# A change to a kernel

A Trainium2 kernel in raw Bass. Each change is traced through the code before it is run; then its result is given, and at the end why.

## The inputs

From the reference program:

~~~python
kernel_name = 'mk_conv_seq_d4_conv_nchw512_2d55c5'
~~~

The reference program's inputs, by name, type and shape:

~~~text
x: float32 [2, 512, 32, 32]
L0_conv_bn1_g: float32 [512]
L0_conv_bn1_b: float32 [512]
L0_conv_bn2_g: float32 [512]
L0_conv_bn2_b: float32 [512]
L0_conv_qw: float32 [8, 64, 64]
L0_conv_kw: float32 [8, 64, 64]
L0_conv_vw: float32 [8, 64, 64]
L0_conv_out_w: float32 [512, 512]
L0_conv_out_b: float32 [512]
L0_conv_off_dw_w: float32 [64, 1, 6, 6]
L0_conv_off_dw_b: float32 [64]
L0_conv_off_pw_w: float32 [2, 64]
L0_conv_cpb_w1: float32 [2, 128]
L0_conv_cpb_b1: float32 [128]
L0_conv_cpb_w2: float32 [128, 128]
L0_conv_cpb_b2: float32 [128]
L0_conv_cpb_w3: float32 [128, 1]
L0_conv_cpb_b3: float32 [1]
L0_conv_mlp_w1: float32 [2048, 512]
L0_conv_mlp_b1: float32 [2048]
L0_conv_mlp_w2: float32 [512, 2048]
L0_conv_mlp_b2: float32 [512]
L1_conv_Wq: float32 [512, 512]
L1_conv_bq: float32 [512]
L1_conv_Wk: float32 [512, 512]
L1_conv_bk: float32 [512]
L1_conv_Wv: float32 [512, 512]
L1_conv_bv: float32 [512]
L1_conv_Wo: float32 [512, 512]
L1_conv_bo: float32 [512]
L1_conv_gamma: float32 [512]
L1_conv_beta: float32 [512]
L2_conv_wf: float32 [128, 512]
L2_conv_bf: float32 [128]
L2_conv_gf: float32 [128]
L2_conv_betaf: float32 [128]
L2_conv_mf: float32 [128]
L2_conv_vf: float32 [128]
L2_conv_wg: float32 [128, 512]
L2_conv_bg: float32 [128]
L2_conv_gg: float32 [128]
L2_conv_betag: float32 [128]
L2_conv_mg: float32 [128]
L2_conv_vg: float32 [128]
L2_conv_wh: float32 [128, 512]
L2_conv_bh: float32 [128]
L2_conv_wv: float32 [512, 128]
L2_conv_bv: float32 [512]
L3_conv_g_w: float32 [1, 512]
L3_conv_g_b: float32 [1]
L3_conv_theta_w: float32 [1, 512]
L3_conv_theta_b: float32 [1]
L3_conv_phi_w: float32 [1, 512]
L3_conv_phi_b: float32 [1]
L3_conv_W_w: float32 [512, 1]
L3_conv_W_b: float32 [512]
L3_conv_bn_gamma: float32 [512]
L3_conv_bn_beta: float32 [512]
L3_conv_bn_mean: float32 [512]
L3_conv_bn_var: float32 [512]
L3_conv_se1_w: float32 [32, 512]
L3_conv_se1_b: float32 [32]
L3_conv_se2_w: float32 [512, 32]
L3_conv_se2_b: float32 [512]
~~~

## The kernel

This version passes the check below. Parts that the changes do not touch are left out, as marked.

~~~python
from contextlib import ExitStack
import numpy as np
import concourse.bass as bass
from concourse import mybir
F32 = mybir.dt.float32
F32R = mybir.dt.float32r
F16 = mybir.dt.float16
BF16 = mybir.dt.bfloat16
I32 = mybir.dt.int32
ACT = mybir.ActivationFunctionType
ALU = mybir.AluOpType
AX = mybir.AxisListType
P = 128
B, C, H, W = 2, 512, 32, 32
HW = H * W
CC = C // P
BLK = CC * B
BANK = 512
NT = HW // BANK
PC = HW // P
# ... lines 21 to 35 left out
BG = B * HEADS
FH = 4 * C
FC = FH // P
MID = C // 4
# ... lines 40 to 70 left out
def flat(ap):
    n = ap.ndim - 1
    names = " ".join("abcdef"[:n])
    return ap.rearrange(f"p {names} -> p ({names})") if n > 1 else ap
def carver(*tensors):
    free = [[flat(t[:]), 0] for t in tensors]
    def room(shape):
        n = int(np.prod(shape[1:]))
        area = next(a for a in free if a[1] + n <= a[0].shape[-1])
        ap = area[0][0:shape[0], area[1]:area[1] + n]
        area[1] += n
        names = "abcdef"[:len(shape) - 1]
        if len(names) > 1:
            ap = ap.rearrange(f"p ({' '.join(names)}) -> p {' '.join(names)}", **dict(zip(names, shape[1:])))
        return ap
    return room
def place(nc, sb, name, shape, rounded_shape=None):
    at = -(-nc.sbuf_base // 32) * 32
# ... lines 89 to 92 left out
class Tables:
    COLS = W * J
    HALFC = COLS // 2
    CH = COLS // BANK
# ... lines 97 to 106 left out
    def load_y_rows(self, K, sp, to, bg):
        for q in range(self.CH):
            for m in range(3):
                at = 32 * q + 3 * m
# ... lines 111 to 115 left out
def split_norm(K, n, tmp, hi_done, lo_done):
# ... lines 117 to 120 left out
    def low(c, dve, step):
# ... lines 122 to 132 left out
    def sem(self, name):
        return self.ctx.enter_context(self.nc.semaphore(name))
    def v(self, name, i=0, n=1, p0=0, p1=P):
        o, _ = VCOL[name]
# ... lines 137 to 146 left out
def stage_front(K, sb, ps):
    nc = K.nc
    K.first_half = nc.sbuf_base
    K.XN = sb("XN", [P, CC, B, HW])
    K.XT = sb("XT", [P, B * PC, C])
    s1 = sb("s1", [P, CC])
    K.QW = QW = sb("QW", [P, CC, P])
    K.KW = KW = sb("KW", [P, CC, P])
    K.VW = VW = sb("VW", [P, CC, DH])
    K.QP = sb("q_phases", [P, BLK, DF, DF, HD, WD])
    qps = [ps(f"qps{i}", [P, BANK]) for i in range(4)]
    K.small = small = K.sem("small_loaded")
    x_in, zero = [K.sem(f"rows_loaded{i}") for i in range(BLK)], K.sem("front_zeroed")
    K.rows_in = x_in
    w_in, kw_in, s1_ready = K.sem("q_weights"), K.sem("kv_weights"), K.sem("s1_ready")
# ... lines 162 to 247 left out
def stage_samples(K, sb, ps):
# ... lines 249 to 268 left out
    scale, unscale, top, untop, mag, mag2, wys, b2t, low, w3abs, sgt, sgb, most = (cs[:, i:i + 1] for i in range(13))
# ... lines 270 to 290 left out
    with nc.Block() as block:
        @block.sync
        def _(sp):
# ... lines 294 to 302 left out
            for axis in range(2):
                for r in range(QT):
                    at = r * n_ax + axis * BG
# ... lines 306 to 310 left out
            for r in range(QT):
                at = r * n_ax + BG
# ... lines 313 to 321 left out
        def _(dve):
# ... lines 323 to 364 left out
            def weights_to_columns():
# ... lines 366 to 368 left out
                nc.vector.tensor_reduce(top, w2t, AX.X, ALU.max, apply_absolute_value=True).then_inc(cw, 1)
                dve.wait_ge(cw, 23)
                nc.vector.tensor_copy(w2p, top.to_broadcast([P, P])).then_inc(cw, 1)
            def columns_scaled():
                dve.wait_ge(w_mm, 2)
                nc.vector.tensor_reduce(most, wps[:, 3 * P:4 * P], AX.X, ALU.max).then_inc(cw, 1)
# ... lines 375 to 382 left out
                nc.vector.tensor_scalar(bl[:, :, 9:12], b2t.unsqueeze(2).to_broadcast([P, 4, 3]), 2.0 ** 13, None, ALU.mult).then_inc(cw, 1)
            def weight_halves():
# ... lines 385 to 388 left out
                nc.vector.tensor_tensor(K.W2L[:], wps[:, P:2 * P], K.W2H[:], ALU.subtract).then_inc(cw, 1)
            def y_weight_pieces():
                dve.wait_ge(w_mm, 4)
                v, n = wps[:, 2 * P:3 * P], 36
                for i in range(3):
# ... lines 394 to 396 left out
                    if i < 2:
                        nc.vector.tensor_tensor(part2[:], v, part1[:], ALU.subtract).then_inc(cw, 1)
# ... lines 399 to 401 left out
                    else:
                        nc.vector.scalar_tensor_tensor(K.WY2[:], part1[:], K.k("piece", i, 1), K.WY2[:], ALU.mult, ALU.add).then_inc(cw, 1)
# ... lines 404 to 406 left out
                for h in range(HALF):
                    nc.vector.tensor_copy(K.WYD[:, h], K.WY2[:, h * DH:(h + 1) * DH].unsqueeze(1).to_broadcast([P, HALF, DH])).then_inc(cw, 1)
# ... lines 409 to 412 left out
            nc.vector.tensor_copy(pwr[:], K.v("pw", 0, 2).unsqueeze(2).to_broadcast([P, 2, P])).then_inc(part, 1)
            dve.wait_ge(taps, len(TAPS))
            dve.wait_ge(part, len(V_TAPS))
            nc.vector.tensor_tensor(acc2[:], acc2[:], acc[:], ALU.add).then_inc(part, 1)
# ... lines 417 to 419 left out
            for axis, grid in enumerate(("pixel_x", "pixel_y")):
                nc.vector.scalar_tensor_tensor(GXY[:, axis], off[:, axis], OFF_SCALE * W / (HD - 1),
                                               K.k(grid).unsqueeze(1).to_broadcast([P, HALF * BLK, J]),
                                               ALU.mult, ALU.add).then_inc(crd, 1)
# ... lines 424 to 429 left out
            def table_low(job):
# ... lines 431 to 433 left out
                nc.vector.tensor_tensor(w[:, :, 0], vals[job % 2], w[:, :, 1], ALU.subtract).then_inc(T.words, 1)
# ... lines 435 to 438 left out
            nc.vector.scalar_tensor_tensor(nt2[:], nt[:], OFF_SCALE, K.k("grid_nt"), ALU.mult, ALU.add).then_inc(part, 1)
# ... lines 440 to 442 left out
            nc.vector.tensor_scalar(nt2[:], nt[:], -1.0, None, ALU.add).then_inc(part, 1)
            dve.wait_ge(part, ntd + 3)
            nc.vector.tensor_tensor(pos, K.k("grid_q").unsqueeze(2).to_broadcast([P, ROWQ, J]),
                                    nt2[:].unsqueeze(1).to_broadcast([P, ROWQ, J]), ALU.subtract).then_inc(tab, 1)
# ... lines 447 to 450 left out
            nc.vector.scalar_tensor_tensor(flat(pos), flat(sg), -1.0, flat(lg), ALU.add, ALU.mult).then_inc(tab, 1)
# ... lines 452 to 456 left out
            nc.vector.tensor_tensor(rest, pos, pieces[:, 0], ALU.subtract).then_inc(tab, 1)
# ... lines 458 to 462 left out
            nc.vector.tensor_tensor(rest, rest, pieces[:, 1], ALU.subtract).then_inc(tab, 1)
# ... lines 464 to 487 left out
        def _(act):
            def xt_from(g):
                act.wait_ge(xt_mm, g + 1)
                nc.scalar.activation(K.XT[:, g], xt_bank(g), ACT.Copy).then_inc(xt_act, 1)
            for n in range(len(TAPS)):
                if n >= 4:
                    act.wait_ge(taps, n - 3)
                nc.scalar.activation(diag[n % 4][:], K.k("ident"), ACT.Copy, scale=K.v("dw_w", TAPS[n])).then_inc(conv, 1)
# ... lines 496 to 503 left out
            nc.scalar.activation(gel[:], flat(acc2[:]), ACT.Gelu, bias=K.v("dw_b")).then_inc(gelu_tanh, 1)
# ... lines 505 to 518 left out
            def high(job):
# ... lines 520 to 525 left out
                else:
                    nc.scalar.activation(vals[job % 2], T.co[job % 2], ACT.Copy, scale=K.WY[:]).then_inc(T.val_done, 1)
                act.wait_ge(T.val_done, job + 1)
                w = hi_lo((T.x, T.y)[a][:, half * T.HALFC:(half + 1) * T.HALFC])
                nc.scalar.activation(w[:, :, 1], vals[job % 2], ACT.Copy, scale=BELOW).then_inc(T.hi_done, 1)
# ... lines 531 to 548 left out
        def _(pe):
# ... lines 550 to 586 left out
            nc.tensor.matmul(wps[:, 2 * P:3 * P], flat(bl[:]), K.k("ident"), start=False, stop=True).then_inc(w_mm, 1)
# ... lines 588 to 610 left out
def stage_bias(K, sb, ps):
    nc = K.nc
    CH = W * J // BANK
# ... lines 614 to 629 left out
    first, second = ([ps(f"l2_{name}_ps{i}", [P, BANK]) for i in range(CH)] for name in ("even", "odd"))
# ... lines 631 to 659 left out
    def fold(dve, i):
        dve.wait_ge(relu, 2 * CH * (i + 1))
        nc.vector.scalar_tensor_tensor(tops[i % 5], bots[i % 2][:], K.RHO[:], tops[i % 5], ALU.mult, ALU.add).then_inc(folded, 1)
# ... lines 663 to 682 left out
    K.last_rows_folded, K.last_rows_summed = last_rows_folded, last_rows_summed
    K.last_rows_copied, K.last_rows_stored = last_rows_copied, last_rows_stored
    room = carver(T.x, T.val, T.co[0])
    K.bias_in = K.rows_in[:4]
    K.summed = (l3, DBL)
    K.bias_slots = [room([P, HALF, PC, J]) for _ in range(4)]
    with nc.Block() as block:
# ... lines 690 to 721 left out
        def _(pe):
# ... lines 723 to 735 left out
            for i in range(DBL):
                bg, n = divmod(i, PER_BG)
                pe.wait_ge(h1, 2 * i + 1)
                for q in range(CH):
                    at = use_by_row(i, q)
                    if at >= CH:
                        pe.wait_ge(*freed[at - CH])
# ... lines 743 to 745 left out
                for q in range(CH):
                    y_term(bg, 2 * n, q, first[use_by_row(i, q) % CH]).then_inc(l2, 1)
# ... lines 748 to 758 left out
        def _(dve):
            def low(bg, job):
                dve.wait_ge(hi_done, JOBS * bg + job + 1)
                w = words_of(bg, job)
                nc.vector.tensor_tensor(w[:, :, 0], val, w[:, :, 1], ALU.subtract).then_inc(words, 1)
            for i in range(DBL):
# ... lines 765 to 772 left out
                for r in range(2):
# ... lines 774 to 776 left out
                    nc.vector.tensor_tensor(hw[i % 3][:, r].rearrange("p (m j) -> p m j", j=J), words_x,
                                            words_y[:, 2 * n + r].unsqueeze(1).to_broadcast([P, W, J]), ALU.max).then_inc(h1, 1)
# ... lines 779 to 785 left out
        def _(act):
            def value(bg, job):
# ... lines 788 to 793 left out
                else:
                    nc.scalar.activation(val, co, ACT.Copy, scale=K.WY[:]).then_inc(val_done, 1)
            def high(bg, job):
# ... lines 797 to 803 left out
                nc.scalar.activation(words_of(bg, job)[:, :, 1], val, ACT.Copy, scale=BELOW).then_inc(hi_done, 1)
# ... lines 805 to 827 left out
def stage_attention(K, sb, ps):
# ... lines 829 to 833 left out
    at = [room([P, HW]) for _ in range(2)]
# ... lines 835 to 837 left out
    sps = [ps(f"score_ps{i}", [P, PC, P]) for i in range(2)]
# ... lines 839 to 851 left out
    with nc.Block() as block:
        @block.sync
        def _(sp):
# ... lines 855 to 859 left out
            for g in range(len(bi), BLK):
# ... lines 861 to 870 left out
                sp.dma_start(K.X[:, c, b], K.dram["x"][b, c * P:(c + 1) * P, :]).then_inc(K.rows_in[BLK - 1], 16)
# ... lines 872 to 917 left out
        def _(dve):
            K.last_rows_folded(dve)
            for k in range(BLK + 1):
                if k < BLK:
# ... lines 922 to 925 left out
                    nc.vector.tensor_tensor(sc[k % 4], sps[k % 2][:].rearrange("p s (h j) -> p s h j", h=HALF),
                                            bi[k % len(bi)].rearrange("p h s j -> p s h j"), ALU.add).then_inc(added, 1)
# ... lines 928 to 930 left out
                    nc.vector.tensor_reduce(mx[:], rows(sc[k % 4]), AX.X, ALU.max).then_inc(peaked, 1)
                if k:
# ... lines 933 to 936 left out
                    nc.vector.tensor_reduce(sm[:], rows(sc[g % 4]), AX.X, ALU.add).then_inc(summed, 1)
# ... lines 938 to 943 left out
            nc.vector.tensor_tensor(K.ow_lo, OW, K.ow_hi.bitcast(F32), ALU.subtract).then_inc(K.ow_split, 1)
            dve.wait_ge(K.ao_high, 1)
            nc.vector.tensor_tensor(K.ao_lo(0), K.ao(0), K.ao_hi(0).bitcast(F32), ALU.subtract).then_inc(K.ao_low, 1)
        @block.gpsimd
        def _(pool):
            for k in range(BLK + 1):
                if k < BLK:
                    pool.wait_ge(peaked, k + 1)
                    nc.gpsimd.tensor_tensor(rows(sc[k % 4]), rows(sc[k % 4]), wide(mx), ALU.subtract).then_inc(shifted, 1)
# ... lines 953 to 959 left out
        def _(act):
            def merged(g):
                act.wait_ge(o_mm, g + 1)
                nc.scalar.activation(K.Q[:, UNITS[g]], out_ps(g), ACT.Copy).then_inc(o_out, 1)
            def columns(g):
# ... lines 965 to 967 left out
                nc.scalar.activation(at[g % 2], tps[:], ACT.Copy).then_inc(t_out, 1)
            K.last_rows_copied(act)
            for k in range(1, BLK + 1):
# ... lines 971 to 977 left out
                if k == 3:
                    act.wait_ge(ow_in, 16)
                    nc.scalar.activation(K.ow_hi, OW, ACT.Copy).then_inc(K.ow_split, 1)
            for g in range(BLK - 4, BLK):
                if g + 1 < BLK:
                    columns(g + 1)
                if g == LATE:
                    act.wait_ge(o_out, CC)
                    nc.scalar.activation(K.ao_hi(0), K.ao(0), ACT.Copy).then_inc(K.ao_high, 1)
                merged(g)
def stage_out_proj(K, sb, ps):
# ... lines 989 to 991 left out
    K.xh_done, K.xl_done, K.x_step = K.sem("xn2_hi_done"), K.sem("xn2_lo_done"), K.sem("xn2_step")
    x_high, x_low = split_norm(K, 0, ps("norm_ps", [P, BANK]), K.xh_done, K.xl_done)
    TILES = B * NT
    with nc.Block() as block:
# ... lines 996 to 1010 left out
        def _(dve):
# ... lines 1012 to 1015 left out
            for i in range(TILES * CC):
                n, o = divmod(i, CC)
                b, t = divmod(n, NT)
                if o == 0 and n + 1 < TILES:
                    dve.wait_ge(K.ao_high, n + 2)
                    nc.vector.tensor_tensor(K.ao_lo(n + 1), K.ao(n + 1), K.ao_hi(n + 1).bitcast(F32), ALU.subtract).then_inc(K.ao_low, 1)
                x = K.X[:, o, b, t * BANK:(t + 1) * BANK]
                dve.wait_ge(mm, i + 1)
                nc.vector.scalar_tensor_tensor(x, pp[i % 4][:], K.v("out_b", o), x, ALU.add, ALU.add).then_inc(out, 1)
                if n == 1:
                    x_low(o, dve, K.x_step)
                if i % 2 and i // 2 < W_FIRST:
                    f = i // 2
                    dve.wait_ge(wh_done, f + 1)
                    nc.vector.tensor_tensor(flat(K.w_lo[:, f]), flat(K.WR[:, f]), flat(K.w_hi[:, f]).bitcast(F32),
                                            ALU.subtract).then_inc(wl_done, 1)
        @block.scalar
        def _(act):
            def high(n):
                if n >= 2:
                    act.wait_ge(mm, CC * (n - 1))
                nc.scalar.activation(K.ao_hi(n), K.ao(n), ACT.Copy).then_inc(K.ao_high, 1)
            high(1)
            act.wait_ge(K.mlp_in, 16 * BLK)
            for f in range(W_FIRST):
                nc.scalar.activation(flat(K.w_hi[:, f]), flat(K.WR[:, f]), ACT.Copy).then_inc(wh_done, 1)
# ... lines 1042 to 1047 left out
def stage_mlp(K, sb, ps):
# ... lines 1049 to 1057 left out
    PAIRS = ((0, 0), (1, 0), (0, 1))
# ... lines 1059 to 1061 left out
    K.lin_w = [room([P, CC, C]) for _ in range(4)]
    K.lin_b = [flat(K.XNA[:])[:, i * C:(i + 1) * C] for i in range(2)]
    K.lin_in = K.sem("l1_w_loaded")
    with nc.Block() as block:
# ... lines 1066 to 1073 left out
        def _(pool):
            for f in range(W_FIRST, FC):
                hi, lo = (flat(w) for w in parts[f])
                nc.gpsimd.tensor_copy(hi, flat(K.WR[:, f])).then_inc(w_step, 1)
                pool.wait_ge(w_step, 2 * (f - W_FIRST) + 1)
                nc.gpsimd.tensor_tensor(lo, flat(K.WR[:, f]), hi.bitcast(F32), ALU.subtract).then_inc(w_step, 1)
# ... lines 1080 to 1123 left out
        def _(dve):
            def add(bt):
                b, t = divmod(bt, NT)
                dve.wait_ge(m2, (bt + 1) * FC)
                for o in range(CC):
                    x = K.X[:, o, b, t * BANK:(t + 1) * BANK]
                    nc.vector.scalar_tensor_tensor(x, pb[o][:], K.v("mlp_b2", o), x, ALU.add, ALU.add).then_inc(out, 1)
            for n in range(N):
# ... lines 1132 to 1134 left out
                nc.vector.tensor_tensor(lo, pa[n % 3][:], hi.bitcast(F32), ALU.subtract).then_inc(lo_done, 1)
                if f == 0 and bt:
                    add(bt - 1)
                if f in NORM and bt + 1 < B * NT:
                    split_norm(K, bt + 1, tmp, K.xh_done, K.xl_done)[1](f - NORM[0], dve, K.x_step)
            add(B * NT - 1)
def stage_linear(K, sb, ps):
# ... lines 1142 to 1145 left out
    room = carver(K.WR)
# ... lines 1147 to 1149 left out
    low = carver(K.w_lo)
    xp = [[low([P, CC, BANK]) for _ in range(2)] for _ in range(2)]
    tt = [low([P, CC, C]) for _ in range(2)]
    low([P, CC, C])
    aT = [sb("aT_hi", [P, CC, C], F32R), low([P, CC, C])]
    low, rest = carver(K.w_lo), carver(K.w_hi2)
    xt = [[low([P, PC, C]) for _ in range(B)], [rest([P, PC, C]) for _ in range(B)]]
    gram = [[low([P, CC, C]) for _ in range(B)], [aT[1], xp[0][0]]]
    wqp = [carver(K.w_hi2)([P, CC, C]), K.w_hi[:, 0:2].rearrange("p f a o -> p (f a) o")]
    wkp = [K.xn2[0][1], K.w_hi[:, 4:6].rearrange("p f a o -> p (f a) o")]
    xs, brow = sb("x_sums", [P, CC, B, 32]), sb("bias_row", [1, C])
# ... lines 1161 to 1164 left out
    Y = carver(K.Q)([P, CC, B, HW])
# ... lines 1166 to 1168 left out
    w_in, zero = K.lin_in, K.sem("mt_zeroed")
# ... lines 1170 to 1183 left out
    AT = {task: n for n, task in enumerate(ORDER)}
    PAIRS = ((0, 0), (1, 0), (0, 1))
# ... lines 1186 to 1196 left out
    xsum = flat(xs[:]).rearrange("p (c k) -> p c k", c=CC)[:, :, 0:33]
    def x_tile(tile):
        b, t = divmod(tile, NT)
        return K.X[:, :, b, t * BANK:(t + 1) * BANK]
    with nc.Block() as block:
        @block.sync
        def _(sp):
# ... lines 1204 to 1206 left out
            sp.dma_start(K.bhr[:], d["bh"].partition_broadcast(P)).then_inc(K.nl_in, 16)
# ... lines 1208 to 1213 left out
        def _(pe):
            pe.wait_ge(w_in, 96)
            for n, (kind, b, i) in enumerate(ORDER):
# ... lines 1217 to 1222 left out
                if kind == "turn":
                    for c in range(CC):
                        last = nc.tensor.transpose(out[:, c * P:(c + 1) * P], K.X[:, c, b, i * P:(i + 1) * P], K.k("ident"))
                elif kind == "gram":
                    need("turn", PC - 1)
                    for s in range(PC):
                        for k, (w, x) in enumerate(PAIRS):
# ... lines 1230 to 1236 left out
                elif kind == "row":
                    pe.wait_ge(summed, B + 3)
                    pe.wait_ge(wq_split, 2)
                    for c in range(CC):
                        for k, (w, x) in enumerate(PAIRS):
                            last = nc.tensor.matmul(out[0:33, :], xsp[w][:, c], wqp[x][:, c], start=(c == 0 and k == 0), stop=(c == CC - 1 and k == 2))
                elif kind == "times_q":
# ... lines 1244 to 1246 left out
                    for c in range(CC):
                        for k, (w, x) in enumerate(PAIRS):
                            last = nc.tensor.matmul(out[:], gram[w][b][:, c, i * P:(i + 1) * P], wqp[x][:, c],
                                                    start=(c == 0 and k == 0), stop=(c == CC - 1 and k == 2))
                elif kind == "m":
                    need("times_q", CC - 1)
                    emptied(pe, AT[("row", 0, 0)])
                    at = slice(32 * b, 32 * b + 1)
                    for o in range(CC):
                        part = slice(o * P, (o + 1) * P)
                        for c in range(CC):
                            nc.tensor.matmul(out[:, part], wv[:, c, part], gq[:, c, part], start=(c == 0), stop=False)
                        last = nc.tensor.matmul(out[:, part], bvr[at, part], wrow[at, part], start=False, stop=True)
# ... lines 1260 to 1262 left out
                elif kind == "times_k":
                    need("times_o", CC - 1)
                    pe.wait_ge(wk_split, 2)
                    for c in range(CC):
                        for k, (w, x) in enumerate(PAIRS):
                            last = nc.tensor.matmul(out[:], wkp[w][:, c, i * P:(i + 1) * P], aT[x][:, c],
                                                    start=(c == 0 and k == 0), stop=(c == CC - 1 and k == 2))
                elif kind == "bias_row":
                    need("times_o", CC - 1)
                    for c in range(CC):
                        for k, (w, x) in enumerate(PAIRS):
# ... lines 1274 to 1280 left out
                elif kind == "y":
# ... lines 1282 to 1285 left out
                    for c in range(CC):
                        for k, (w, x) in enumerate(PAIRS):
# ... lines 1288 to 1291 left out
        def _(dve):
            dve.wait_ge(zero, 1)
            nc.vector.memset(xs[:], 0.0).then_inc(summed, 1)
            dve.wait_ge(summed, 1)
            stats = 0
            for n, (kind, b, i) in enumerate(ORDER):
                src = bank[n % 8]
                if (kind, b, i) in (("gram", 0, 2), ("gram", 1, 1)):
                    nc.vector.tensor_reduce(xs[:, :, b, 0], K.X[:, :, b], AX.X, ALU.add).then_inc(summed, 1)
                if (kind, b, i) == ("gram", 1, 2):
                    dve.wait_ge(summed, B + 2)
                    nc.vector.tensor_tensor(xsp[1][:], xsum, xsp[0][:].bitcast(F32), ALU.subtract).then_inc(summed, 1)
                if (kind, b, i) == ("mirror", 0, 0):
                    dve.wait_ge(wq_split, 1)
                    nc.vector.tensor_tensor(wqp[1], wq, wqp[0].bitcast(F32), ALU.subtract).then_inc(wq_split, 1)
                if (kind, b, i) in TILE_AT:
                    tile = TILE_AT[(kind, b, i)]
                    dve.wait_ge(x_high, tile + 1)
                    nc.vector.tensor_tensor(xp[(tile + 1) % 2][1], x_tile(tile), xp[(tile + 1) % 2][0].bitcast(F32), ALU.subtract).then_inc(x_low, 1)
                if (kind, b, i) == ("gram", 0, 1):
                    dve.wait_ge(wk_split, 1)
                    nc.vector.tensor_tensor(bkp[1][:], K.v("bk", 0, CC), bkp[0][:].bitcast(F32), ALU.subtract)
                    nc.vector.tensor_tensor(wkp[1], wk, wkp[0].bitcast(F32), ALU.subtract).then_inc(wk_split, 1)
# ... lines 1315 to 1318 left out
                elif kind == "row":
                    nc.vector.scalar_tensor_tensor(wrow[:], bqr[0:33], float(HW), src[0:33, :], ALU.mult, ALU.add).then_inc(by_dve, 1)
                elif kind == "times_q":
                    dve.wait_ge(summed, 2 + b)
                    nc.vector.scalar_tensor_tensor(gq[:, i], bqr, xs[:, i, b, 0:1], src[:], ALU.mult, ALU.add).then_inc(by_dve, 1)
# ... lines 1324 to 1327 left out
                elif kind in SPLIT:
                    part = parts(kind, b, i)
                    dve.wait_ge(high, sum(k in SPLIT for k, _, _ in ORDER[:n + 1]))
                    nc.vector.tensor_tensor(part[1], src[:, i * P if kind == "gram" else 0:], part[0].bitcast(F32), ALU.subtract).then_inc(by_dve, 1)
                elif kind == "bias_row":
                    nc.vector.tensor_copy(brow[:], src[0:1, :]).then_inc(by_dve, 1)
                elif kind == "bias":
                    nc.vector.tensor_tensor(bb[:], src[:, 0:CC], K.v("bo", 0, CC), ALU.add).then_inc(by_dve, 1)
                elif kind == "y":
# ... lines 1337 to 1339 left out
                    nc.vector.scalar_tensor_tensor(part, src[:], bb[:, o:o + 1],
                                                   K.X[:, o, b, t * BANK:(t + 1) * BANK], ALU.add, ALU.add).then_inc(by_dve, 1)
# ... lines 1342 to 1345 left out
            for o in range(CC):
                nc.vector.bn_aggr(mv[:, o], flat(st[:, o])).then_inc(s_step, 1)
# ... lines 1348 to 1355 left out
            nc.vector.tensor_tensor(sh[:], K.v("beta", 0, CC), sh[:], ALU.subtract).then_inc(s_step, 1)
            dve.wait_ge(s_step, n + 4)
            for o, b in [(o, b) for o in range(2) for b in range(B)] + [(2, 0)]:
                nc.vector.tensor_scalar(K.X[:, o, b], Y[:, o, b], inv[:, o:o + 1], sh[:, o:o + 1], ALU.mult, ALU.add).then_inc(nrm, 1)
        @block.scalar
        def _(act):
            for n, (kind, b, i) in enumerate(ORDER):
                if (kind, b, i) in TILE_AT:
                    tile = TILE_AT[(kind, b, i)]
                    act.wait_ge(mm, AT[FREE[tile]] + 1)
                    nc.scalar.activation(xp[(tile + 1) % 2][0], x_tile(tile), ACT.Copy).then_inc(x_high, 1)
                if (kind, b, i) == ("gram", 1, 0):
                    act.wait_ge(mm, AT[("gram", 0, CC - 1)] + 1)
                    nc.scalar.activation(wqp[0], wq, ACT.Copy).then_inc(wq_split, 1)
                if (kind, b, i) == ("gram", 1, 2):
                    act.wait_ge(summed, B + 1)
                    nc.scalar.activation(xsp[0][:], xsum, ACT.Copy).then_inc(summed, 1)
                if (kind, b, i) == ("gram", 0, 0):
                    nc.scalar.activation(bkp[0][:], K.v("bk", 0, CC), ACT.Copy)
                    nc.scalar.activation(wkp[0], wk, ACT.Copy).then_inc(wk_split, 1)
                src = bank[n % 8][:]
                if kind in SPLIT:
                    act.wait_ge(mm, n + 1)
                    nc.scalar.activation(parts(kind, b, i)[0], src[:, i * P if kind == "gram" else 0:], ACT.Copy).then_inc(high, 1)
# ... lines 1380 to 1382 left out
            nc.scalar.activation(inv[:], mv[:, :, 1], ACT.Sqrt, bias=K.eps[:]).then_inc(sq, 1)
            act.wait_ge(s_step, N_ST + 4)
            for o, b in ((2, 1), (3, 0), (3, 1)):
                nc.scalar.activation(K.X[:, o, b], Y[:, o, b], ACT.Identity, bias=sh[:, o:o + 1], scale=inv[:, o:o + 1])
def stage_nonlocal(K, sb, ps):
    nc = K.nc
    wf, wg, wh = K.fgh_w
    wv, bhr = K.nl_wv, K.bhr
    room = carver(K.WR)
    room([P, 4 * B * HW])
# ... lines 1393 to 1398 stand in the diff
    K.sel_q, K.sel_k, K.sel_m, K.gw = room([P, B, P]), room([P, B, P]), room([P, B * NT, P]), room([P, CC, 32])
    eT = carver(K.Q)([P, PC, HW])
    sc, bi = sb("fg_sc", [P, 2]), sb("fg_bi", [P, 2])
    nm, sm, rs = sb("nmax", [P, B * PC]), sb("esum", [P, B * PC]), sb("erec", [P, B * PC])
    sps = [ps(f"fg_ps{i}", [P, HW]) for i in range(2)]
    tps = ps("eT_ps", [P, HW])
    zps = [ps(f"z_ps{i}", [P, BANK]) for i in range(2)]
    SC = float(MID) ** -0.5
    w_in, cf, cs = K.nl_in, K.sem("fg_coef"), K.sem("fg_sqrt")
    fg_mm, fg_out, fg_low, h_mm, h_out = K.sem("fg_mm"), K.sem("fg_out"), K.sem("fg_low"), K.sem("h_mm"), K.sem("h_out")
# ... lines 1409 to 1415 stand in the diff
        @block.gpsimd
        def _(pool):
            nc.gpsimd.memset(K.gw, 0.0).then_inc(sel, 1)
            nc.gpsimd.memset(K.sel_q, 0.0).then_inc(sel, 1)
            nc.gpsimd.memset(K.sel_k, 0.0).then_inc(sel, 1)
            pool.wait_ge(sel, 3)
            for b in range(B):
                q, k = (w[:, b].rearrange("p (t u r) -> p t u r", t=NT, u=2) for w in (K.sel_q, K.sel_k))
                for t in range(NT):
                    n = 32 * (NT * b + t)
                    nc.gpsimd.tensor_copy(q[:, t, :, 0:2], K.k("ident", n + 1, 1).unsqueeze(2).to_broadcast([P, 2, 2])).then_inc(sel, 1)
                    nc.gpsimd.tensor_copy(k[:, :, t, 0], K.k("ident", n + 2, 1).to_broadcast([P, NT])).then_inc(sel, 1)
                    nc.gpsimd.tensor_copy(k[:, :, t, 1], K.k("ident", 3, 1).to_broadcast([P, NT])).then_inc(sel, 1)
            for n in range(B * NT):
                nc.gpsimd.tensor_copy(K.sel_m[:, n], K.k("ident", 32 * n + 2, 1).to_broadcast([P, P])).then_inc(sel, 1)
            pool.wait_ge(sel, 3 + 4 * B * NT)
# ... lines 1432 to 1447 stand in the diff
                    b, s = divmod(4 * i + r, PC)
                    for c in range(CC):
# ... lines 1450 to 1455 stand in the diff
                b, s = divmod(n, PC)
                if n >= 2:
                    pe.wait_ge(exd, n - 1)
                for t in range(NT):
                    for k, (x, y) in enumerate(PAIRS):
                        last = nc.tensor.matmul(sps[n % 2][:, t * BANK:(t + 1) * BANK], fg[0][x][:, b, s * P:(s + 1) * P],
                                                fg[1][y][:, b, t * BANK:(t + 1) * BANK], start=(k == 0), stop=(k == 2))
                last.then_inc(s_mm, 1)
            def turn(n):
                pe.wait_ge(sts, 2 * n + 2)
# ... lines 1466 to 1470 left out
            def weigh(b):
                pe.wait_ge(t_out, PC * (b + 1))
                for t in range(NT):
                    if b:
                        pe.wait_ge(o_out, b * NT * CC - NT + t + 1)
                    for m in range(PC):
                        last = nc.tensor.matmul(zps[t][:], hT[:, b * PC + m], eT[:, m, t * BANK:(t + 1) * BANK],
                                                start=(m == 0), stop=(m == PC - 1))
                    last.then_inc(z_mm, 1)
                for i in range(NT * CC):
# ... lines 1481 to 1483 left out
                    if i >= 2:
                        pe.wait_ge(o_out, k - 1)
                    nc.tensor.matmul(zps[i % 2][:], wv[:, o * P:(o + 1) * P], z[:, t * BANK:(t + 1) * BANK],
                                     start=True, stop=True).then_inc(o_mm, 1)
            for k in range(STEPS):
                if k < B * PC:
                    scores(k)
                if k >= 2:
                    turn(k - 2)
                if k in TAIL:
# ... lines 1494 to 1499 stand in the diff
            nc.vector.tensor_tensor(K.bn_a[:], K.bn_t[:], K.v("bn_gamma", 0, CC), ALU.mult).then_inc(bn, 1)
            dve.wait_ge(bn, 2)
            nc.vector.tensor_tensor(K.bn_t[:], K.v("W_b", 0, CC), K.v("bn_mean", 0, CC), ALU.subtract).then_inc(bn, 1)
            dve.wait_ge(bn, 3)
            nc.vector.tensor_tensor(K.bn_t[:], K.bn_t[:], K.bn_a[:], ALU.mult).then_inc(bn, 1)
            dve.wait_ge(bn, 4)
            nc.vector.tensor_tensor(K.bn_t[:], K.bn_t[:], K.v("bn_beta", 0, CC), ALU.add).then_inc(bn, 1)
            nc.vector.tensor_tensor(K.bn_a[:], K.bn_a[:], K.v("W_w", 0, CC), ALU.mult).then_inc(bn, 1)
            dve.wait_ge(bn, 6)
            dve.wait_ge(cs, 1)
# ... lines 1510 to 1512 left out
            for k, (g, cb, be, me) in enumerate((("gf", "bf", "betaf", "mf"), ("gg", "bg", "betag", "mg"))):
                n = 1 + 4 * k
                col = slice(k, k + 1)
                nc.vector.tensor_tensor(sc[:, col], bi[:, col], K.v(g), ALU.mult).then_inc(cf, 1)
                dve.wait_ge(cf, n + 1)
                nc.vector.tensor_tensor(bi[:, col], K.v(cb), K.v(me), ALU.subtract).then_inc(cf, 1)
                dve.wait_ge(cf, n + 2)
                nc.vector.tensor_tensor(bi[:, col], bi[:, col], sc[:, col], ALU.mult).then_inc(cf, 1)
                dve.wait_ge(cf, n + 3)
                nc.vector.tensor_tensor(bi[:, col], bi[:, col], K.v(be), ALU.add).then_inc(cf, 1)
                dve.wait_ge(cf, n + 4)
            for i in range(NF):
# ... lines 1525 to 1535 stand in the diff
                dve.wait_ge(mxd, 2 * n + 1)
                nc.vector.tensor_scalar(nm[:, n:n + 1], rs[:, n:n + 1], -SC, None, ALU.mult).then_inc(mxd, 1)
            def norm(n):
                dve.wait_ge(exd, n + 1)
                nc.vector.reciprocal(rs[:, n:n + 1], sm[:, n:n + 1]).then_inc(sts, 1)
                dve.wait_ge(sts, 2 * n + 1)
                nc.vector.tensor_scalar(ex[n % 3], ex[n % 3], rs[:, n:n + 1], None, ALU.mult).then_inc(sts, 1)
            def project(b):
                for i in range(NT * CC):
                    t, o = divmod(i, CC)
                    x = K.X[:, o, b, t * BANK:(t + 1) * BANK]
                    dve.wait_ge(o_mm, b * NT * CC + i + 1)
                    nc.vector.scalar_tensor_tensor(x, zps[i % 2][:], K.v("bv2", o), x, ALU.add, ALU.add).then_inc(o_out, 1)
            for k in range(STEPS):
                if k < B * PC:
                    peak(k)
                if 1 <= k <= B * PC:
                    norm(k - 1)
                if k in TAIL:
                    project(TAIL[k])
        @block.scalar
        def _(act):
            act.wait_ge(K.eps_ready, 1)
# ... lines 1559 to 1564 stand in the diff
                act.wait_ge(fg_mm, i + 1)
                nc.scalar.activation(fg[k][0][:, b], sps[i % 2][:], ACT.Relu, bias=bi[:, k:k + 1], scale=sc[:, k:k + 1])
                nc.scalar.activation(sps[i % 2][:], sps[i % 2][:], ACT.Relu, bias=bi[:, k:k + 1], scale=sc[:, k:k + 1]).then_inc(fg_out, 1)
            def exps(n):
                act.wait_ge(mxd, 2 * n + 2)
                if n >= 3:
                    act.wait_ge(t_mm, n - 2)
                nc.scalar.activation(ex[n % 3], sps[n % 2][:], ACT.Exp, bias=nm[:, n:n + 1], scale=SC,
                                     accum_out=sm[:, n:n + 1]).then_inc(exd, 1)
            for k in range(STEPS):
                if k >= 2:
# ... lines 1576 to 1579 left out
                    nc.scalar.activation(eT[:, :, s * P:(s + 1) * P], tps[:].rearrange("p (m n) -> p m n", m=PC), ACT.Copy).then_inc(t_out, 1)
                if k < B * PC:
                    exps(k)
                if k in TAIL:
                    b = TAIL[k]
                    for t in range(NT):
                        if b:
                            act.wait_ge(o_mm, b * NT * CC)
                            for c in range(2 * t, 2 * t + 2):
                                act.wait_ge(o_out, NT * CC)
                                nc.scalar.activation(ex[c % 2], K.X[:, c, 0], ACT.Copy, accum_out=K.av[:, c, 0:1]).then_inc(mean, 1)
                                act.wait_ge(mean, c + 1)
                        act.wait_ge(z_mm, b * NT + t + 1)
                        nc.scalar.activation(z[:, t * BANK:(t + 1) * BANK], zps[t][:], ACT.Copy).then_inc(z_out, 1)
            for c in range(CC):
                act.wait_ge(o_out, (B - 1) * NT * CC + c + 1)
                act.wait_ge(mean, CC + c)
                nc.scalar.activation(ex[2][:, 0:BANK], K.X[:, c, B - 1, 0:BANK], ACT.Copy, accum_out=K.av[:, c, 1:2]).then_inc(mean, 1)
def stage_rank_one(K, sb, ps):
# ... lines 1599 to 1601 left out
    room = carver(K.WR)
# ... lines 1603 to 1610 left out
    out = carver(K.Q)([P, CC * B, HW])
# ... lines 1612 to 1631 left out
    with nc.Block() as block:
# ... lines 1633 to 1642 left out
        def _(pe):
            pe.wait_ge(w_pad, 1)
            for c in range(CC):
                for n in range(B * NT):
                    b, t = divmod(n, NT)
                    last = nc.tensor.matmul(gps[32 * n:32 * n + 32, :], gw[:, c], K.X[:, c, b, t * BANK:(t + 1) * BANK],
# ... lines 1649 to 1671 left out
            def arguments(r):
# ... lines 1673 to 1675 left out
                for t in range(NT):
# ... lines 1677 to 1684 left out
                    for u in range(2):
                        at = 32 * (2 * t + u)
                        last = nc.tensor.matmul(args[k % 3][:, u], keys[b][at:at + 32, jj * P:(jj + 1) * P], queries[b][at:at + 32, :],
                                                start=True, stop=True, tile_position=(at, 0))
                    last.then_inc(a_mm, 1)
            def weigh(r):
# ... lines 1691 to 1696 left out
                for t in range(NT):
                    k = NT * r + t
                    pe.wait_ge(ex, k + 1)
                    for u in range(2):
                        at, n = 32 * (2 * t + u), 32 * (NT * b + u)
                        last = nc.tensor.matmul(acc[b][at:at + 32, :], rows_t[:, jj, n:n + 32], e[k % EB][:, u],
                                                start=(jj == 0), stop=(jj == JJ - 1), tile_position=(0, at))
# ... lines 1704 to 1709 left out
            def replicate(b, t):
# ... lines 1711 to 1713 left out
                for r in range(JJ):
                    last = nc.tensor.matmul(y_ps(b, t)[:, r * P:(r + 1) * P], num[:, b, r, t:t + 1].to_broadcast([P, P]), K.k("ident"),
# ... lines 1716 to 1731 left out
        def _(dve):
            nc.vector.tensor_copy(gw[:, :, 0:3], K.v("gtp_w", 0, 3 * CC).rearrange("p (c k) -> p c k", k=3)).then_inc(w_pad, 1)
            dve.wait_ge(av_in, CC)
            nc.vector.tensor_tensor(av[:, :, 1], av[:, :, 1], K.av_b[:], ALU.add).then_inc(head, 1)
            nc.vector.tensor_tensor(rb[:], K.v("gtp_b"), K.k("rank", 2, 1), ALU.add).then_inc(head, 1)
            nc.vector.tensor_scalar(nb[:], K.v("se2_b", 0, CC), -1.0, None, ALU.mult).then_inc(head, 1)
            dve.wait_ge(head, 3)
            nc.vector.tensor_scalar(av[:], av[:], 1.0 / HW, None, ALU.mult).then_inc(av_d, 1)
            dve.wait_ge(g_out, 1)
            nc.vector.tensor_reduce(mm[:, 0:1], rows, AX.X, ALU.max).then_inc(ends, 1)
            nc.vector.tensor_reduce(mm[:, 1:2], rows, AX.X, ALU.min).then_inc(ends, 1)
            dve.wait_ge(p_mm, 1)
            by_end = pps.rearrange("p (b t k) -> p b k t", b=B, k=2)
            nc.vector.tensor_reduce(mx[:, :, 0], by_end[:, :, 0], AX.X, ALU.max).then_inc(ends, 1)
            nc.vector.tensor_reduce(mx[:, :, 1], by_end[:, :, 1], AX.X, ALU.min).then_inc(ends, 1)
            dve.wait_ge(ends, 4)
            nc.vector.tensor_scalar(mx[:], mx[:], K.k("rank", 0, 1), K.k("rank", 1, 1), ALU.mult, ALU.add).then_inc(ends, 1)
            dve.wait_ge(ends, 5)
            for b, q in enumerate((args[0][:, 0], gps[:])):
# ... lines 1751 to 1755 left out
            nc.vector.tensor_scalar(gate[:], gate[:], 1.0, None, ALU.add).then_inc(coef, 1)
# ... lines 1757 to 1759 left out
            nc.vector.tensor_tensor(ga[:], gate[:], K.bn_a[:].unsqueeze(2).to_broadcast([P, CC, B]), ALU.mult).then_inc(coef, 1)
            nc.vector.tensor_tensor(gd[:], gate[:], K.bn_t[:].unsqueeze(2).to_broadcast([P, CC, B]), ALU.mult).then_inc(coef, 1)
            dve.wait_ge(coef, 4)
            for b in range(B):
                for c in range(CC):
                    nc.vector.tensor_scalar(K.X[:, c, b], K.X[:, c, b], gd[:, c, b:b + 1], None, ALU.add).then_inc(xg, 1)
            def quotient(b):
                dve.wait_ge(c_mm, b + 1)
                v = turned[b][:].rearrange("p (r t u k) -> p r t k u", r=JJ, t=NT, u=2)
                nc.vector.tensor_reduce(den[:, b], v[:, :, :, 3], AX.X, ALU.add).then_inc(col, 1)
                nc.vector.tensor_reduce(num[:, b], v[:, :, :, 0], AX.X, ALU.add).then_inc(col, 1)
# ... lines 1771 to 1774 left out
            def outputs(b, t):
                dve.wait_ge(y_mm, NT * b + t + 1)
                dve.wait_ge(xg, CC * (b + 1))
                part = slice(t * BANK, (t + 1) * BANK)
                for c in range(CC):
                    nc.vector.scalar_tensor_tensor(out[:, CC * b + c, part], y_ps(b, t), ga[:, c, b:b + 1], K.X[:, c, b, part],
                                                   ALU.mult, ALU.add).then_inc(o_out, 1)
# ... lines 1782 to 1790 left out
        def _(act):
            for c in range(CC):
                if c:
                    act.wait_ge(av_in, c)
                nc.scalar.activation(scaled[1], K.X[:, c, B - 1, BANK:], ACT.Copy, accum_out=K.av_b[:, c:c + 1]).then_inc(av_in, 1)
# ... lines 1796 to 1801 left out
            nc.scalar.activation(keys[0], args[0][:, 1], ACT.Copy).then_inc(k_out, 1)
            act.wait_ge(t_mm, 1)
            nc.scalar.activation(rows_t, args[2][:, 0].rearrange("p (r n) -> p r n", r=JJ), ACT.Copy).then_inc(t_out, 1)
            act.wait_ge(qk_mm, 4)
            nc.scalar.activation(keys[1], args[2][:, 1], ACT.Copy).then_inc(k_out, 1)
# ... lines 1807 to 1816 left out
            nc.scalar.activation(sums[1], small[:], ACT.Copy).then_inc(s_out, 1)
def build(nc, dram):
    with ExitStack() as ctx:
        K = Kit(nc, ctx, dram)
        sb, _ = tensors(nc, ctx)
        K.vecs, K.consts = sb("vecs", [P, VN]), sb("consts_sb", [P, KN])
        K.eps = sb("eps", [P, 1])
        K.X = sb("X", [P, CC, B, HW])
        K.WX, K.WY = sb("pos_wx", [P, 2]), sb("pos_wy", [P, 1])
        K.W2H, K.W2L = sb("W2H", [P, BIASF], F16), sb("W2L", [P, BIASF], F16)
        K.WY2 = sb("y_weights", [P, BIASF], BF16)
        K.WYD = sb("y_weights_halves", [P, HALF, HALF, DH], BF16)
        K.W3, K.RHO = sb("W3", [P, 62]), sb("sign_ratio", [P, 1])
        K.dl = nc.dram_tensor("pos_table", (2, BG, W, J), F32).ap()
        K.dyp = nc.dram_tensor("y_pieces", (BG, 3, H, J), BF16).ap()
        K.db = nc.dram_tensor("bias_scratch", (BG, HW, J), F32).ap()
        K.eps_ready = K.sem("eps_ready")
        K.tables = Tables(K)
# ... lines 1835 to 1956 left out
~~~

## The check

Each version is built for the chip and then run in the instruction-level simulator with its race detector on. The run must end, and the outputs must be finite and agree with the reference within bounds. A version can fail by a data race, a semaphore race, a deadlock, NaN or inf, wrong values, a read of memory that it has not written, or a refusal by the build. The simulator fills memory that was never written with NaN and refuses most reads of bytes that still belong to an earlier tile.

## Change 1, to the kernel above

~~~diff
--- before.py
+++ after.py
@@ -1393,6 +1393,11 @@
     low = carver(K.w_lo)
     fg = [[low([P, B, HW]) for _ in range(2)] for _ in range(2)]
     PAIRS = ((0, 0), (1, 0), (0, 1))
+    first = carver(K.w_hi)
+    xs = [[room_of([P, CC, HW]) for _ in range(2)] for room_of in (first, low)]
+    w_both = flat(K.KVBD[:])[:, 0:2 * CC * MID].rearrange("p (k c m) -> p k c m", k=2, c=CC)
+    ws = [K.xn2[0][p][:, 0:2].rearrange("p k (c m) -> p k c m", m=MID) for p in range(2)]
+    XH = 2
     hT = room([P, B * PC, MID])
     ex = [room([P, HW]) for _ in range(3)]
     z = room([P, HW])
@@ -1409,7 +1414,10 @@
     s_mm, mxd, exd, sts, t_mm, t_out = K.sem("nl_score"), K.sem("nl_max"), K.sem("nl_exp"), K.sem("nl_step"), K.sem("nl_tr"), K.sem("nl_tr_out")
     z_mm, z_out, o_mm, o_out = K.sem("z_mm"), K.sem("z_out"), K.sem("nlo_mm"), K.sem("nlo_out")
     bn, mean, sel = K.sem("bn3_step"), K.sem("mean_sums"), K.sem("selection")
-    NF = 2 * B
+    split_hi, split_lo = K.sem("fg_split_hi"), K.sem("fg_split_lo")
+    NF, NH = 2 * B, B * PC // 4
+    def x_part(q):
+        return slice(q * CC // XH, (q + 1) * CC // XH)
     TAIL = {PC * (b + 1) + 1: b for b in range(B)}
     STEPS = B * PC + 2
     with nc.Block() as block:
@@ -1432,16 +1440,7 @@
         @block.tensor
         def _(pe):
             pe.wait_ge(w_in, 80)
-            for i in range(NF):
-                b, k = divmod(i, 2)
-                if i >= 2:
-                    pe.wait_ge(fg_low, i - 1)
-                for t in range(NT):
-                    for c in range(CC):
-                        last = nc.tensor.matmul(sps[i % 2][:, t * BANK:(t + 1) * BANK], (wf, wg)[k][:, c],
-                                                K.X[:, c, b, t * BANK:(t + 1) * BANK], start=(c == 0), stop=(c == CC - 1))
-                last.then_inc(fg_mm, 1)
-            for i in range(B * PC // 4):
+            def h_conv(i):
                 if i >= 2:
                     pe.wait_ge(h_out, i - 1)
                 for r in range(4):
@@ -1450,6 +1449,27 @@
                         last = nc.tensor.matmul(zps[i % 2][:, r * MID:(r + 1) * MID], K.X[:, c, b, s * P:(s + 1) * P], wh[:, c],
                                                 start=(c == 0), stop=(c == CC - 1))
                 last.then_inc(h_mm, 1)
+            def fg_conv(i):
+                b, k = divmod(i, 2)
+                if i >= 2:
+                    pe.wait_ge(fg_low, i - 1)
+                for t in range(NT):
+                    for n, (w, x) in enumerate(PAIRS):
+                        for c in range(CC):
+                            if k == 0 and t == 0 and c % (CC // XH) == 0 and n != 1:
+                                pe.wait_ge((split_hi, split_lo)[x], 1 + XH * b + c // (CC // XH) + 1)
+                            if i == 0 and t == 0 and n == 1 and c == 0:
+                                pe.wait_ge(split_lo, 1)
+                            last = nc.tensor.matmul(sps[i % 2][:, t * BANK:(t + 1) * BANK], ws[w][:, k, c],
+                                                    xs[b][x][:, c, t * BANK:(t + 1) * BANK],
+                                                    start=(n == 0 and c == 0), stop=(n == 2 and c == CC - 1))
+                last.then_inc(fg_mm, 1)
+            for i in range(NH // 2):
+                h_conv(i)
+            for i in range(NF):
+                fg_conv(i)
+            for i in range(NH // 2, NH):
+                h_conv(i)
             pe.wait_ge(fg_low, NF)
             pe.wait_ge(h_out, B * PC // 4)
             def scores(n):
@@ -1494,6 +1514,21 @@
                     weigh(TAIL[k])
         @block.vector
         def _(dve):
+            def h_rows(i):
+                dve.wait_ge(h_mm, i + 1)
+                nc.vector.tensor_tensor(hT[:, 4 * i:4 * i + 4], zps[i % 2][:].rearrange("p (r m) -> p r m", r=4),
+                                        bhr[:].unsqueeze(1).to_broadcast([P, 4, MID]), ALU.add).then_inc(h_out, 1)
+            dve.wait_ge(split_hi, 1)
+            nc.vector.tensor_tensor(ws[1], w_both, ws[0].bitcast(F32), ALU.subtract).then_inc(split_lo, 1)
+            for b in range(B):
+                for q in range(XH):
+                    at = x_part(q)
+                    dve.wait_ge(split_hi, 1 + XH * b + q + 1)
+                    nc.vector.tensor_tensor(xs[b][1][:, at], K.X[:, at, b], xs[b][0][:, at].bitcast(F32), ALU.subtract).then_inc(split_lo, 1)
+                if b == 0:
+                    dve.wait_ge(w_in, 80)
+                    for i in range(NH // 2):
+                        h_rows(i)
             dve.wait_ge(cs, 2)
             nc.vector.reciprocal(K.bn_t[:], K.bn_a[:]).then_inc(bn, 1)
             dve.wait_ge(bn, 1)
@@ -1525,11 +1560,8 @@
                 b, k = divmod(i, 2)
                 dve.wait_ge(fg_out, i + 1)
                 nc.vector.tensor_tensor(fg[k][1][:, b], sps[i % 2][:], fg[k][0][:, b].bitcast(F32), ALU.subtract).then_inc(fg_low, 1)
-            dve.wait_ge(w_in, 80)
-            for i in range(B * PC // 4):
-                dve.wait_ge(h_mm, i + 1)
-                nc.vector.tensor_tensor(hT[:, 4 * i:4 * i + 4], zps[i % 2][:].rearrange("p (r m) -> p r m", r=4),
-                                        bhr[:].unsqueeze(1).to_broadcast([P, 4, MID]), ALU.add).then_inc(h_out, 1)
+            for i in range(NH // 2, NH):
+                h_rows(i)
             def peak(n):
                 dve.wait_ge(s_mm, n + 1)
                 nc.vector.tensor_reduce(rs[:, n:n + 1], sps[n % 2][:], AX.X, ALU.max).then_inc(mxd, 1)
@@ -1559,6 +1591,12 @@
             nc.scalar.activation(sc[:, 1:2], K.v("vg"), ACT.Sqrt, bias=K.eps[:])
             nc.scalar.activation(sc[:, 0:1], K.v("vf"), ACT.Sqrt, bias=K.eps[:]).then_inc(cs, 1)
             nc.scalar.activation(K.bn_a[:], K.v("bn_var", 0, CC), ACT.Sqrt, bias=K.eps[:]).then_inc(cs, 1)
+            act.wait_ge(w_in, 80)
+            nc.scalar.activation(ws[0], w_both, ACT.Copy).then_inc(split_hi, 1)
+            for b in range(B):
+                for q in range(XH):
+                    at = x_part(q)
+                    nc.scalar.activation(xs[b][0][:, at], K.X[:, at, b], ACT.Copy).then_inc(split_hi, 1)
             act.wait_ge(cf, 9)
             for i in range(NF):
                 b, k = divmod(i, 2)
~~~

### Trace

1. The diff, hunk by hunk.
 - Views: `first = carver(K.w_hi)`; `xs[0]` takes two `[P, CC, HW]` rooms from `K.w_hi`, and `xs[1]` two from `low`, after `fg`. `w_both` views `K.KVBD`; `ws` views `K.xn2[0][0..1]`; `XH = 2`.
 - Semaphores `split_hi`, `split_lo`; `NH = 4`; `x_part`.
 - PE: order is now h_conv 0,1, fg_conv 0..3, h_conv 2,3. fg uses three float32r products in place of fp32.
 - DVE: weight split, x splits, and h_rows 0,1 moved early, before the bn and coefficient work. h_rows 2,3 replace the old loop.
 - ACT: rounding copies of the weights and of x, before `cf`.

2. Constants: B=2, CC=4, HW=1024, BANK=512, NT=2, PC=8, MID=128, FC=16. `x_part(0)` is 0:2 and `x_part(1)` is 2:4. `w_both` has 2*4*128=1024 columns. `ws` takes `[:, 0:2]` of an xn2 tile `[P, 4, 512]`, since `wkp[0]` is one, and splits 512 into 4x128. The shapes agree.

3. Do the split counts match? ACT raises `split_hi` to 1 (weights), 2 and 3 (b=0), 4 and 5 (b=1). DVE raises `split_lo` the same way. PE waits `1 + XH * b + c // 2 + 1`: for b=0, 2 at c=0 and 3 at c=2; for b=1, 4 and 5. Pass n=0 waits on `split_hi` and n=2 on `split_lo`, for x=0 and x=1. Pass n=1 reads `ws[1]`, covered by `pe.wait_ge(split_lo, 1)`. For k=1 and t=1 PE has already met the waits. Each semaphore has one incrementing engine, and ScalarE and VectorE are strict FIFO in the Trainium skill's PSUM page. The counts close.

4. Deadlock? PE h_conv 0,1 need only `w_in` 80. ACT's copies need `w_in` and no DVE result. DVE h_rows 0,1 need `h_mm` 1,2, which come before any fg work. fg_conv 2 needs `fg_low` 1, from ACT's `fg_out` and DVE. `cf` needs `cs`, raised before the copies. h_conv 2 needs `h_out` 1, already given by the early h_rows. No cycle appears.

5. PSUM: `sps` two tensors of 2 banks, `tps` 2, `zps` 2, total 8, unchanged. The fg group has start at n=0,c=0 and stop at n=2,c=3, one group per bank. h_conv 2 reuses `zps[0]` after `h_out >= 1`. This closes.

6. Do the new rooms fit? `xs[0]` needs 2*4096=8192 elements of `K.w_hi`. `K.w_hi[:, 0:2].rearrange("p f a o -> p (f a) o")` serves as `[P, 4, 512]`, so one f is 1024 elements, and 8 chunks are needed. `K.w_hi[:, 4:6]` in `stage_linear` makes it at least 6 chunks. The definition of `K.w_hi` is left out; 8 is consistent. `K.w_lo` in stage_linear carves 4*2048 + 2*2048 + 2048 + 2048 = 16384. In this stage `fg` takes 4*2048=8192 and `xs[1]` 2*4096=8192, exactly 16384. That fits.

7. Is `K.w_lo` memory of its own? Its allocation is left out, so the printed sizes are added. `K.WR` has FC=16 chunks of 1024 fp32, 64 KiB. `K.w_lo` has 16384 four-byte elements, 64 KiB. `w_hi2` holds at least 2*4096 elements (`rest([P, PC, C])` twice), 32 KiB; `w_hi` at least 24 KiB. `K.X` is 32 KiB; `K.Q` holds `[P, CC, B, HW]`, 32 KiB. The sum is 64+64+32+24+32+32=248 KiB, above the 224 KiB active per partition in the Trainium skill's SBUF page. Something must share bytes.

8. Which pair shares? The split `nc.vector.tensor_tensor(flat(K.w_lo[:, f]), flat(K.WR[:, f]), flat(K.w_hi[:, f])...)` has the form of an in-place subtraction with chunk f of both, and `place(..., rounded_shape=None)` takes a second, rounded shape for a tensor at a chosen address. In this stage `room = carver(K.WR)` is followed by `room([P, 4 * B * HW])`, whose result is thrown away: 8192 elements, exactly the size of the four `fg` rooms `[P, B, HW]` carved from `low`. That skip has a purpose only if `K.w_lo` and `K.WR` begin at the same bytes. So `K.w_lo` is the float32r view of `K.WR`.

9. What lies in the second half of those bytes? From `room`, in element offsets: `hT` 8192:10240; `ex[0..2]` 10240:13312; `z` 13312:14336; `K.sel_q` 14336:14592; `K.sel_k` to 14848; `K.sel_m` to 15360; `K.gw` to 15488. From `low`: `xs[1][0]` 8192:12288 and `xs[1][1]` 12288:16384. The old code had `low` stop at 8192, so there was no overlap. Now there is.

10. First conflict by engines. Pool begins the block with `nc.gpsimd.memset(K.gw, 0.0)` and the sel memsets, with no printed wait in front of them. DVE writes `xs[1][1][:, 2:4]`, offsets 14336:16384, after `dve.wait_ge(split_hi, 5)`. Nothing on DVE waits for `sel`, and Pool waits for no `split_lo`. Two engines write the same bytes unordered.

11. Second conflict. h_rows 0 and 1 write `hT[:, 0:8]`, offsets 8192:9216, on DVE after `h_mm`. ACT writes `xs[1][0][:, 0:2]`, offsets 8192:10240, directly after its b=0 copies, with no wait on `h_out`. Unordered again, and PE later reads `xs[1][0]` for b=1. The data would also be wrong: `hT` for b=0 or the x part is overwritten.

12. Third. h_rows 2,3 write 9216:10240 after `h_mm` 3, which follows fg_conv 3 on PE, so that read of `xs[1][0]` is ordered. `ex` writes follow `mxd` and the scores, also ordered. Only steps 10 and 11 lack an order.

13. Are the new operands legal? ACT writes float32r copies, and DVE subtracts with `bitcast(F32)`, both in SBUF; the matmuls take float32r on both sides. Project's write of `K.X` follows `o_mm`, after PE waited for the splits. `w_both` supposes wf and wg at the head of `K.KVBD`; those lines are left out.

14. Weighing: the counts, banks and order of waits are sound. The overlap of `xs[1]` with `hT` and with the selection tables rests on the shared memory of `K.WR` and `K.w_lo`, which the skip and the space sum support. The accesses are unordered on every schedule, so the race detector should stop before wrong values show. A lesser chance is a refusal because `K.w_hi` is too small. The forecast is a data race.

Verdict before the run: it fails with a data race (chance of passing: 12 in 100).

### Result

The version failed with a data race.

~~~text
RaceCondition: Single-core race (core 0)
WRITE(mlp_w) without proper synchronization with prior op WRITE(mlp_w_r_912) which is Activation instruction #2551, but this WRITE is only synchronized with Activation instructions through #2550.
Prior Instruction I-31058 : ACT Activation out=[dt.float32r@mlp_w_r_912_set+8192:[[16384, 128], [1, 2048]]] in=[dt.float32@X_set+1024:[[8192, 128], [2048, 2], [1, 1024]], 0, 1, 0] func=ActivationFunctionType.Copy  update:S[fg_split_hi]++1
Current Instruction I-30838 : DVE TensorTensor wait:S[h_mm]>=1 out=[dt.float32@mlp_w_set+8192:[[16384, 128], [1, 512]]] in=[dt.float32@z_ps0_set:[[512, 128], [1, 512]], dt.float32@bh_rep_set:[[128, 128], [0, 4], [1, 128]]] op=AluOpType.add  update:S[h_out]++1
~~~

## Trying a fix

Step 11 found this: I-31058 is ACT's copy of `x_part(0)` for b=1 (X offset 1024) into `xs[1][0]`, elements 8192:10240; I-30838 is `h_rows(0)` writing `hT` at 8192:8704 after only `h_mm` 1. Both names cover the bytes of `K.WR`.

~~~diff
--- before.py
+++ after.py
@@ -1395,5 +1395,5 @@
     PAIRS = ((0, 0), (1, 0), (0, 1))
     first = carver(K.w_hi)
-    xs = [[room_of([P, CC, HW]) for _ in range(2)] for room_of in (first, low)]
+    xs = [[room_of([P, CC, HW]) for _ in range(2)] for room_of in (first, carver(K.w_hi2))]
     w_both = flat(K.KVBD[:])[:, 0:2 * CC * MID].rearrange("p (k c m) -> p k c m", k=2, c=CC)
     ws = [K.xn2[0][p][:, 0:2].rearrange("p k (c m) -> p k c m", m=MID) for p in range(2)]
~~~

`xs[1]` now needs 8192 elements of `K.w_hi2`, which `stage_linear` already fills with two `[P, PC, C]` rooms for rounded matmul operands. `low` again ends at 8192, so `hT`, `ex`, `z` and the selection tables keep their bytes, which also cures step 10. The split counts do not move. The risk is that left-out lines put weights for this stage into `K.w_hi2`, or that `K.w_hi` is short; both look less likely than a pass. Chance of passing: 77 in 100.

The patched version passed the check.

The run confirms the cure, and that the forecast's risk about left-out lines did not come true; it does not single out step 10's overlap, and the patched version was not run on a chip. The cause's "after only `h_mm` 1" is too narrow: DVE had also waited for `split_hi` 3 and `w_in` 80. All of the change stays, with no added wait; `K.w_hi2` is taken up, and no other printed place needs mending.

## Why change 1 failed

The rule, from the message, is that two engines' writes to the same bytes need an order. DVE's last wait on ACT before `h_rows(0)` is `split_hi` 3, which covers the weights and the two b=0 copies but not the first b=1 copy. ACT waits for no `h_out`.

Before the change `low` stopped at 8192, where `hT` begins, and ACT made no rounded copies of x in this stage, so the writes of `hT` needed no order against ACT's writes through `low`.

On a chip the data would be wrong as well (not run): these `hT` rows must last until `weigh`, and the rounded x until fg_conv 2 and 3, so either order destroys one.

The trace in hindsight. Steps 8, 9 and 11 decided it, and they hold.

The alias in step 8 was inferred, since the allocations are left out; the message settles it. The size of `K.w_hi` in step 6 and the place of wf and wg in step 13 rested on left-out lines; the patched version keeps both uses and passes.

Step 10's conflict, Pool's writes against `xs[1][1][:, 2:4]`, is not in the message. It follows from the same overlap, and the patched version does not have it, because `xs[1]` left those bytes.

To carry over. When a change carves more rooms from one view of a buffer, lay the offsets of every carver over the same bytes side by side, looking for a skipped room that reveals the alias, and check each overlap for an order between the engines that also puts each new write after the last use of the data it replaces; where both must live at once, as here, they need separate bytes.
